# A change to a kernel

A Trainium2 kernel in raw Bass for eight cores. Each change is traced through the code before it is run; then its result is given, and at the end why.

## The inputs

From the reference program:

~~~python
kernel_name = 'mk_sandwich_d1_jaxref_1024_06d1b7'
~~~

The reference program's inputs, by name, type and shape, before any split over the cores:

~~~text
L0_attn_x: float32 [8, 2048, 1024]
L0_attn_in_proj_w: float32 [4096, 1024]
L0_attn_conv_w: float32 [2048, 1, 4]
L0_attn_conv_b: float32 [2048]
L0_attn_x_proj_w: float32 [33, 2048]
L0_attn_dt_proj_w: float32 [2048, 1]
L0_attn_dt_proj_b: float32 [2048]
L0_attn_A_log: float32 [2048, 16]
L0_attn_D: float32 [2048]
L0_attn_out_proj_w: float32 [1024, 2048]
L0_ffn_Wq: float32 [16, 1024, 64]
L0_ffn_Wk: float32 [16, 1024, 64]
L0_ffn_Wv: float32 [16, 8, 1024, 64]
L0_ffn_Wo: float32 [16, 8, 64, 1024]
L0_ffn_Wsel_v: float32 [16, 8, 1024]
L0_ffn_Wsel_o: float32 [16, 8, 1024]
L0_ffn_ln1_g: float32 [1024]
L0_ffn_ln1_b: float32 [1024]
L0_ffn_ln2_g: float32 [1024]
L0_ffn_ln2_b: float32 [1024]
L0_ffn_W1: float32 [1024, 4096]
L0_ffn_b1: float32 [4096]
L0_ffn_W2: float32 [4096, 1024]
L0_ffn_b2: float32 [1024]
~~~

## The kernel

This version passes the check below. Parts that the changes do not touch are left out, as marked.

~~~python
import numpy as np
import ml_dtypes
from contextlib import ExitStack
import concourse.bass as bass
import concourse.mybir as mybir
from concourse.bass_utils import run_bass_kernel_spmd
F32 = mybir.dt.float32
BF16 = mybir.dt.bfloat16
FP16 = mybir.dt.float16
AF = mybir.ActivationFunctionType
OP = mybir.AluOpType
AX = mybir.AxisListType
bf16 = ml_dtypes.bfloat16
S, D, DIN, NN = 2048, 1024, 2048, 16
ST, DC, KD = 16, 16, 8
TC, TW = 4, 512
HH, PP, EE, FF = 16, 64, 8, 4096
EPS = 1e-5
def _host_prep(inp):
# ... lines 20 to 24 left out
    aux["winp_x"] = t[:16].copy()
    aux["winp_z"] = t[16:].copy()
# ... lines 27 to 34 left out
    aux["alog"] = np.ascontiguousarray(
        alog.reshape(DC, 128, NN).transpose(1, 0, 2).reshape(128, DC * NN))
# ... lines 37 to 84 left out
def _build():
    nc = bass.Bass("TRN2", target_bir_lowering=False)
    def din(name, shape, dt=F32):
        return nc.dram_tensor(name, list(shape), dt, kind="ExternalInput").ap()
# ... lines 89 to 96 left out
    d_alog = din("alog", [128, DC * NN])
# ... lines 98 to 114 left out
    d_out = nc.dram_tensor("out", [S, D], F32, kind="ExternalOutput").ap()
    d_x1sp = nc.dram_tensor("x1_sp", [S, D], F32, kind="Internal").ap()
    d_xpd = nc.dram_tensor("xp_d", [65, S], BF16, kind="Internal").ap()
    d_asp = nc.dram_tensor("a_sp", [S, D], BF16, kind="Internal").ap()
    d_mhat = nc.dram_tensor("mhat_sp", [16, S], BF16, kind="Internal").ap()
    d_osp = nc.dram_tensor("o_sp", [16, 64, S], BF16, kind="Internal").ap()
    d_w1b = nc.dram_tensor("w1b", [32, 128, 1024], BF16, kind="Internal").ap()
# ... lines 122 to 127 stand in the diff
    ident_16 = nc.inline_tensor(np.eye(128, dtype=np.float16), name="ident16").ap()
    p2np = np.zeros((2, 128), dtype=bf16)
    p2np[0, :64] = 1
    p2np[1, 64:] = 1
# ... lines 132 to 138 left out
    sbt = lambda name, shape, dt: es.enter_context(nc.sbuf_tensor(name, list(shape), dt))
    c_convw = sbt("c_convw", [128, DC * 4], F32)
    c_convb = sbt("c_convb", [128, DC], F32)
    c_dskip = sbt("c_dskip", [128, DC], F32)
    c_dtw = sbt("c_dtw", [128, DC], F32)
    c_dtb = sbt("c_dtb", [128, DC], F32)
    c_A = sbt("c_A", [128, DC * NN], F32)
    c_id = sbt("c_id", [128, 128], BF16)
# ... lines 147 to 158 left out
    semn, cnt = {}, {}
    def mksem(*names):
        for n in names:
            semn[n] = es.enter_context(nc.semaphore(n))
            cnt[n] = 0
# ... lines 164 to 170 stand in the diff
        return cnt[name]
    def wge(eng, name, val):
        if val > 0:
            eng.wait_ge(semn[name], val)
    def dma(eng, qname, out, in_):
        eng.dma_start(out=out, in_=in_).then_inc(semn[qname], 16)
        cnt[qname] += 16
        return cnt[qname]
    def repl_ap(src_row_ap, width, off_elems=0, nparts=128):
        t0 = src_row_ap
        return bass.AP(t0.tensor, t0.offset + off_elems,
                       [[t0.ap[0][0], 1], [0, nparts], [1, width]])
    block = es.enter_context(nc.Block())
    @block.sync
    def _(sync):
        for dst, src in [(c_convw, d_convw), (c_convb, d_convb), (c_dskip, d_dskip),
                         (c_dtw, d_dtw), (c_dtb, d_dtb),
                         (c_id, ident_bf), (c_id16, ident_16), (c_p2, p2pat), (c_p16, p16pat),
                         (c_ones64, ones64), (c_b1, d_b1), (c_b2, d_b2row)]:
            dma(sync, "qc", dst[:], src)
    QS_CONST = cnt["qc"]
    @block.gpsimd
    def _(gp):
        dma(gp, "qga", c_A[:], d_alog)
    QG_ALOG = cnt["qga"]
    @block.scalar
    def _(s):
        wge(s, "qga", QG_ALOG)
        inc(s.activation(c_A[:], c_A[:], AF.Exp), "s")
    S_AEXP = cnt["s"]
    @block.vector
    def _(v):
        v.memset(c_eps[:], EPS)
        wge(v, "s", S_AEXP)
        inc(v.tensor_scalar(c_A[:], c_A[:], -1.0, None, op0=OP.mult), "v")
# ... lines 206 to 218 left out
    def _(sync):
        for g in range(4):
            buf = xga if g % 2 == 0 else xgb
            if g >= 2:
                wge(sync, "v", A_V0 + 3 * (g - 1))
            for i in range(4):
                sti = g * 4 + i
                dma(sync, "ax0" if g % 2 == 0 else "ax1", buf[:, i * D:(i + 1) * D],
                    d_x[sti * 128:(sti + 1) * 128, :])
    @block.vector
    def _(v):
        for g in range(4):
            buf = xga if g % 2 == 0 else xgb
            wge(v, "ax0" if g % 2 == 0 else "ax1", 16 * 4 * (g // 2 + 1))
            for i in range(4):
                last = v.tensor_reduce(stA["sum"][:, i:i + 1],
                                       buf[:, i * D:(i + 1) * D], axis=AX.X, op=OP.add)
# ... lines 236 to 238 left out
            for i in range(4):
                last = v.scalar_tensor_tensor(stA["var"][:, i:i + 1],
                                              stA["ssq"][:, i:i + 1], 1.0 / D,
                                              stA["m2"][:, i:i + 1],
                                              op0=OP.mult, op1=OP.subtract)
# ... lines 244 to 247 left out
            for i in range(4):
                last = v.tensor_scalar(xng[:, i * D:(i + 1) * D],
                                       buf[:, i * D:(i + 1) * D],
                                       stA["nm"][:, i:i + 1], stA["r"][:, i:i + 1],
                                       op0=OP.add, op1=OP.mult)
            inc(last, "v")
    @block.scalar
    def _(s):
        def evacA(g):
            wge(s, "t", A_T0 + g + 1)
            for j in range(8):
                last = s.copy(ln0T(j)[:, g * 512:(g + 1) * 512],
# ... lines 260 to 292 left out
    def _(t):
        wge(t, "qc", QS_CONST)
        for g in range(4):
            wge(t, "v", A_V0 + 3 * g + 3)
            if g >= 1:
                wge(t, "eps", A_E0 + g)
            for j in range(8):
                for i in range(4):
                    last = t.transpose(psT[:, (j * 4 + i) * 128:(j * 4 + i + 1) * 128],
                                       xng[:, i * D + j * 128: i * D + (j + 1) * 128],
                                       c_id[:])
            inc(last, "t")
# ... lines 305 to 309 left out
    sbb = lambda name, shape, dt: esSB.enter_context(nc.sbuf_tensor(name, list(shape), dt))
    wbufB = [sbb(f"wbufB{i}", [128, 1024], BF16) for i in range(2)]
    xsB = [sbb(f"xsB{i}", [128, 2051], F32) for i in range(2)]
    caccB = [sbb(f"caccB{i}", [128, 2048], F32) for i in range(2)]
    B_T0, B_S0, B_V0, B_E0 = (cnt["t"], cnt["s"], cnt["v"], cnt["eps"])
    @block.vector
    def _(v):
        v.memset(xsB[0][:, 0:3], 0.0)
        inc(v.memset(xsB[1][:, 0:3], 0.0), "v")
    B_VMEM = cnt["v"]
    @block.gpsimd
    def _(gp):
        wge(gp, "eps", A_EVAC_END)
        for m in range(16):
            if m >= 2:
                wge(gp, "t", B_T0 + m - 1)
            dma(gp, "bw0" if m % 2 == 0 else "bw1", wbufB[m % 2][:], d_winpx[m])
            dma(gp, "wzc", d_wzb[m], d_winpz[m])
    @block.tensor
    def _(t):
        for m in range(16):
            wge(t, "bw0" if m % 2 == 0 else "bw1", 16 * (m // 2 + 1))
            if m == 0:
                wge(t, "eps", A_EVAC_END)
            if m >= 2:
                wge(t, "eps", B_E0 + (m - 2) + 1)
            ps = psA if m % 2 == 0 else psB
            for n in range(4):
                for k in range(8):
                    last = t.matmul(ps[:, n * 512:(n + 1) * 512],
                                    wbufB[m % 2][:, k * 128:(k + 1) * 128],
                                    ln0T(k)[:, n * 512:(n + 1) * 512],
                                    start=(k == 0), stop=(k == 7))
            inc(last, "t")
    @block.scalar
    def _(s):
# ... lines 346 to 348 left out
        for m in range(16):
# ... lines 350 to 355 left out
            for n in range(4):
                last = s.copy(xsB[m % 2][:, 3 + n * 512: 3 + (n + 1) * 512],
# ... lines 358 to 364 left out
    def _(v):
        wge(v, "qc", QS_CONST)
        for m in range(16):
# ... lines 368 to 371 left out
            f = inc(v.tensor_scalar(ca[:], x0[:, 0:2048],
                                    c_convw[:, 4 * m: 4 * m + 1],
                                    c_convb[:, m:m + 1], op0=OP.mult, op1=OP.add), "vf")
            for kk in range(1, 4):
                wge(v, "vf", f)
                last = v.scalar_tensor_tensor(ca[:], x0[:, kk:kk + 2048],
                                              c_convw[:, 4 * m + kk: 4 * m + kk + 1],
                                              ca[:], op0=OP.mult, op1=OP.add)
                if kk < 3:
                    f = inc(last, "vf")
# ... lines 382 to 387 stand in the diff
        dma(gp, "qcx", xprojT_sb[:], d_xprojT)
    @block.tensor
    def _(t):
        wge(t, "qcx", 16)
        wge(t, "s", B_SILU_END)
        for n in range(4):
            ps = psA if n % 2 == 0 else psB
            if n == 0:
                wge(t, "eps", B_E0 + 16)
            if n >= 2:
                wge(t, "eps", C_E0 + (n - 2) + 1)
            for k in range(16):
                last = t.matmul(ps[0:65, 0:512],
                                xprojT_sb[:, k * 65:(k + 1) * 65],
                                xc_tile(k)[:, n * 512:(n + 1) * 512],
                                start=(k == 0), stop=(k == 15))
            inc(last, "t")
    @block.scalar
    def _(s):
        for n in range(4):
            wge(s, "t", C_T0 + n + 1)
            ps = psA if n % 2 == 0 else psB
            inc(s.copy(xp_sb[0:65, n * 512:(n + 1) * 512], ps[0:65, 0:512]), "eps")
    @block.sync
    def _(sync):
        for n in range(4):
            wge(sync, "eps", C_E0 + n + 1)
            dma(sync, "xps", d_xpd[:, n * 512:(n + 1) * 512],
                xp_sb[0:65, n * 512:(n + 1) * 512])
# ... lines 417 to 422 left out
    def _(t):
        wge(t, "eps", C_E0 + 4)
        for st in range(16):
            last = t.transpose(psBT[:, st * 16:(st + 1) * 16],
                               xp_sb[0:16, st * 128:(st + 1) * 128],
                               c_id[0:16, 0:16])
        inc(last, "t")
    @block.scalar
    def _(s):
        wge(s, "t", BT_T0 + 1)
        inc(s.copy(c_bT[:], psBT[:, 0:256]), "eps")
# ... lines 434 to 437 left out
    sbd = lambda name, shape, dt: esSD.enter_context(nc.sbuf_tensor(name, list(shape), dt))
    psD = lambda name, shape, dt: esSD.enter_context(nc.psum_tensor(name, list(shape), dt))
    NX, LAG, NH, NHC, NDA, NWO = 3, 8, 8, 4, 4, 4
    psX = psD("psX", [128, NX * TW], F32)
    psY = [psD(f"psY{i}", [128, TW], F32) for i in range(2)]
    psZ = psD("psZ", [128, TW], F32)
    psO = psD("psO", [128, 1024], F32)
    dtr_b = [sbd(f"dtr_b{i}", [128, TW], BF16) for i in range(2)]
    cb_sb = sbd("cb_sb", [128, NN * TW], BF16)
    diagB = [sbd(f"diagB{i}", [128, NN * 128], BF16) for i in range(8)]
    dtD = [sbd(f"dtD{i}", [128, TW], F32) for i in range(2)]
    daD = [sbd(f"daD{i}", [128, TW], F32) for i in range(NDA)]
    uD = [sbd(f"uD{i}", [128, TW], BF16) for i in range(2)]
# ... lines 451 to 456 stand in the diff
    woD = [sbd(f"woD{i}", [128, 1024], BF16) for i in range(NWO)]
    xrD = sbd("xrD", [128, D], F32)
    srcbD = sbd("srcbD", [128, D], BF16)
    bnD = sbd("bnD", [128, 12], F32)
    mvD = [sbd(f"mvD{i}", [128, 2], F32) for i in range(2)]
    lvD = [sbd(f"lvD{i}", [128, 1], F32) for i in range(2)]
    rD = [sbd(f"rD{i}", [128, 1], F32) for i in range(2)]
# ... lines 464 to 470 stand in the diff
    NTOK = TC * 4
    chunk = lambda di: slice((di // DC) * TW, (di // DC + 1) * TW)
    xch = lambda di: xc_tile(di % DC)[:, chunk(di)]
    OPQ, OPK = 60, 2
    ops = {}
    for i in range(NTOK - 4):
        base = (i // 4 + 1) * DC * NN + OPQ * (i % 4) + 20
        for k in range(16):
            ops.setdefault(base + OPK * k, []).append(("op", i, k))
        for nm, at in [("lnA", 33), ("xrm", 34), ("lnC", 36), ("lnD", 37), ("src", 39)]:
            ops.setdefault(base + at, []).append((nm, i, 0))
# ... lines 482 to 492 left out
    def op_pe(t, i, k):
        if k == 0:
# ... lines 495 to 497 left out
            if tail_buf(i) and j is None:
                wge(t, "scv", NG)
            if i % 4 == 0:
                wge(t, "gy", (i // 4 + 1) * DC)
# ... lines 502 to 508 left out
        inc(last, "ot")
    def stats_dve(v, src, b):
        v.bn_stats(bnD[:, 0:6], src[:, 0:512])
        wge(v, "vf", inc(v.bn_stats(bnD[:, 6:12], src[:, 512:1024]), "vf"))
# ... lines 513 to 519 left out
    def op_dve(v, nm, i):
        if nm == "lnA":
            wge(v, "ot", 16 * (i + 1))
            stats_dve(v, pso(i), 0)
        elif nm == "lnC":
            wge(v, "lns", 2 * i + 1)
            inc(v.scalar_tensor_tensor(xrt(i), pso(i), rD[0][:, 0:1], xrt(i),
                                       op0=OP.mult, op1=OP.add), "ln")
# ... lines 528 to 532 left out
    def op_act(s, nm, i):
# ... lines 534 to 538 left out
        elif nm == "src":
# ... lines 540 to 543 left out
            rstd_act(s, 1)
            inc(s.activation(srct(i), xrt(i), AF.Identity, scale=rD[1][:, 0:1],
                             bias=nmD[1][:, 0:1]), "lns")
    def dt_act(s, di):
# ... lines 548 to 561 stand in the diff
            wge(s, "gy", di - 1)
        inc(s.activation(szD[di % 2][:], psZ[:], AF.Silu), "szs")
    def ut_act(s, di):
        wge(s, "ut", di + 1)
# ... lines 566 to 578 stand in the diff
                            start=True, stop=True)
        inc(last, "ut")
    def z_pe(t, di):
        wge(t, "ute", di + 1)
        wge(t, f"wz{di % 2}", 16 * (di // 2 + 1))
        for k in range(8):
# ... lines 585 to 606 stand in the diff
    @block.vector
    def _(v):
# ... lines 609 to 623 stand in the diff
                        op_dve(v, nm, i)
                wge(v, "da", g + 1)
# ... lines 626 to 636 stand in the diff
                                         hcol[:, c0:c0 + 1],
                                         op0=OP.mult, op1=OP.add), "scv")
        for i in range(NTOK - 4, NTOK):
            for nm in ["lnA", "lnC", "lnD"]:
                op_dve(v, nm, i)
    @block.scalar
    def _(s):
        wge(s, "qc", QS_CONST)
# ... lines 645 to 651 stand in the diff
            if n == 1 and di + 1 < NDI:
                if (di + 1) % DC == 0:
                    tc1 = (di + 1) // DC
                    wge(s, f"dtr{tc1 % 2}", 16 * (tc1 // 2 + 1))
# ... lines 656 to 665 stand in the diff
            if n == 0:
                wge(s, "dts", di + 1)
            if g >= NDA:
                wge(s, "scv", g - NDA + 1)
            dc = di % DC
            inc(s.activation(daD[g % NDA][:], dtD[di % 2][:], AF.Exp,
                             scale=c_A[:, dc * NN + n: dc * NN + n + 1]), "da")
        for i in range(NTOK - 4, NTOK):
            for nm in ["xrm", "src"]:
                op_act(s, nm, i)
    @block.tensor
    def _(t):
        wge(t, "eps", BT_DONE)
        wge(t, "qc", QS_CONST)
        ut_pe(t, 0)
        for g in range(NG + LAG):
            di, n = g // NN, g % NN
            if g < NG:
                tc = di // DC
                if g % (DC * NN) == 0:
                    wge(t, "dg", 32 * (tc + 1))
                if n == 0:
                    wge(t, "ute", di + 1)
                if g >= NX:
                    wge(t, "scv", g - NX + 1)
# ... lines 691 to 696 left out
                inc(last, "bx")
                if n == 1:
                    z_pe(t, di)
                if n == 11 and di + 1 < NDI:
                    ut_pe(t, di + 1)
            gl = g - LAG
# ... lines 703 to 714 stand in the diff
                if nm == "op":
                    op_pe(t, i, k)
        for i in range(NTOK - 4, NTOK):
            for k in range(16):
                op_pe(t, i, k)
    @block.gpsimd
    def _(gp):
        def diag_gp(tc, sb, n2):
# ... lines 723 to 725 left out
            idb = bass.AP(c_id[:].tensor, c_id[:].offset, [c_id[:].ap[0], [0, 2], [1, 128]])
            bcol = bass.AP(c_bT[:].tensor, c_bT[:].offset + blk * 16 + n2 * 2,
                           [c_bT[:].ap[0], [1, 2], [0, 128]])
            inc(gp.tensor_tensor(o, idb, bcol, op=OP.mult), "dg")
        wge(gp, "qc", QS_CONST)
# ... lines 731 to 735 left out
        for p in range(NG // 2):
            tc = p // (DC * 8)
            if p % (DC * 8) == 0:
                if p == 0:
                    todo = ([("c", d_woutb[k], d_woutT[k]) for k in range(16)]
                            + [("pc", d_wob[4 * k:4 * k + 4], d_wo[4 * k:4 * k + 4])
                               for k in range(16)]
                            + [("pc", d_w1b[4 * k:4 * k + 4], d_w1[4 * k:4 * k + 4])
                               for k in range(8)]
                            + [("pc", d_w2b[4 * k:4 * k + 4], d_w2[4 * k:4 * k + 4])
                               for k in range(8)])
# ... lines 747 to 752 stand in the diff
                wge(gp, "ysp", p - NHC + 1)
            s0 = (2 * p) % NH
            inc(gp.tensor_tensor(hcD[p % NHC][:], h_band[:, s0 * TW:(s0 + 2) * TW],
                                 cb_sb[:, (p % 8) * 2 * TW:(p % 8 + 1) * 2 * TW],
                                 op=OP.mult), "hp")
# ... lines 758 to 760 left out
            if p % 8 == 5 and todo:
                q, o, i_ = todo.pop(0)
                if q == "c":
                    dma(gp, "woc", o, i_)
                else:
                    dma(gp, "pc", o, i_)
    @block.sync
    def _(sync):
        wge(sync, "xps", C_XP_DONE)
        def dtr_ld(tc):
            if tc >= 2:
                wge(sync, "dts", (tc - 1) * DC)
            dma(sync, f"dtr{tc % 2}", dtr_b[tc % 2][:],
                repl_ap(d_xpd[64:65, :], TW, off_elems=tc * TW))
        def cb_ld(tc, p):
            if tc >= 1:
                wge(sync, "hp", tc * DC * 8 - 8 + p + 1)
            r = d_xpd[32 + 2 * p:33 + 2 * p, :]
            dma(sync, CBS[p], cb_sb[:, p * 2 * TW:(p + 1) * 2 * TW].rearrange(
                "p (n w) -> p n w", n=2),
                bass.AP(r.tensor, r.offset + tc * TW,
                        [[0, 128], [S, 2], [1, TW]]))
        def wz_ld(di):
            if di >= 2:
# ... lines 785 to 790 stand in the diff
            if x < 16:
                wge(sync, "woc", 16 * 16)
            dma(sync, WOS[x % NWO], woD[x % NWO][:], d_woutb[x % 16])
        def xr_ld(i):
            j = prev_user(i)
            if j is not None:
# ... lines 797 to 803 stand in the diff
            wge(sync, "ln", 3 * i + 2)
            dma(sync, f"sx{i % 2}", d_x1sp[i * 128:(i + 1) * 128, :], xrt(i))
        def src_st(i):
            wge(sync, "lns", 2 * i + 2)
            dma(sync, f"ssr{i % 2}", d_srcsp[i * 128:(i + 1) * 128, :], srct(i))
        ev = []
        def at(key, fn, *args):
            ev.append((key, len(ev), fn, args))
        opg = {(i, k): g for g, l in ops.items() for nm, i, k in l if nm == "op"}
        for i in range(NTOK - 4, NTOK):
            for k in range(16):
                opg[(i, k)] = NG + 40 + (i - NTOK + 4) * 40 + 2 * k
        for tc in range(TC):
            at(tc * 256 - 200, dtr_ld, tc)
            for p in range(8):
# ... lines 819 to 824 stand in the diff
                prev = opg[((x - NWO) // 16, (x - NWO) % 16)] if x >= NWO else 0
                at(max(prev + 1, opg[(i, k)] - 40), wo_ld, x)
            l0 = opg[(i, 15)]
            at(l0 - 12, xr_ld, i)
            at(l0 + 8, x1_st, i)
            at(l0 + 11, src_st, i)
        for _, _, fn, args in sorted(ev, key=lambda e: (e[0], e[1])):
# ... lines 832 to 834 left out
    mksem("mh", "hr", "os0", "os1", "eq", "eqr", "eq0", "eq1", "eq2", "eq3", "fw0", "fw1", "hq", "oq0", "oq1", "po0", "po1", "ow0", "ow1",
# ... lines 836 to 846 left out
    srcre = [esEs.enter_context(nc.sbuf_tensor(f"srcreE{i}", [128, 2 * D], BF16))
# ... lines 848 to 850 left out
    def _(gp):
        wge(gp, "ot", 256)
        wge(gp, "ssr0", cnt["ssr0"])
        wge(gp, "ssr1", cnt["ssr1"])
        for st in range(16):
            if st >= 4:
                wge(gp, "s", E_S0 + st - 3)
            dma(gp, f"eq{st % 4}", srcre[(st // 2) % 2][:, (st % 2) * D:(st % 2 + 1) * D],
                d_srcsp[st * 128:(st + 1) * 128, :])
    @block.tensor
    def _(t):
        for st in range(16):
            wge(t, f"eq{st % 4}", 16 * (st // 4 + 1))
            if st >= 2:
                wge(t, "s", E_S0 + st - 1)
            src = srcre[(st // 2) % 2][:, (st % 2) * D:(st % 2 + 1) * D]
            half = (st % 2) * 1024
            for j in range(8):
                last = t.transpose(psE[:, half + j * 128: half + (j + 1) * 128],
                                   src[:, j * 128:(j + 1) * 128], c_id[:])
            inc(last, "t")
    @block.scalar
    def _(s):
        for st in range(16):
            wge(s, "t", E_T0 + st + 1)
            half = (st % 2) * 1024
            dst = bass.AP(act_a[:].tensor, act_a[:].offset + st * 128,
                          [act_a[:].ap[0], [S, 8], [1, 128]])
            inc(s.copy(dst, psE[:, half:half + 1024].rearrange(
                "p (j c) -> p j c", j=8)), "s")
# ... lines 881 to 890 left out
    def _(gp):
        wge(gp, "ot", 256)
        wge(gp, "t", F_T0)
        dma(gp, "qcx", wselF[0][:], d_wsel[0])
        dma(gp, "qcx", wselF[1][:], d_wsel[1])
        for m in range(16):
            if m >= 2:
                wge(gp, "t", F_T0 + 2 * (m - 1))
            QG_QK[m] = dma(gp, "fw0" if m % 2 == 0 else "fw1", wqkF[m % 2][:], d_wqk[m])
# ... lines 900 to 917 left out
    def _(s):
        for m in range(16):
            for half in range(2):
                hm = 2 * m + half
                wge(s, "t", F_T0 + hm + 1)
                for n in range(2):
                    nn = half * 2 + n
                    ps = psF1[:, (half * 2 + n) * 512:(half * 2 + n + 1) * 512]
                    last = s.copy(role(m)[:, nn * 512:(nn + 1) * 512], ps)
                inc(last, "s")
# ... lines 928 to 934 left out
    def _(sync):
        wge(sync, "t", F_T0)
        dma(sync, "eqr", cosR[:], d_cosr)
        dma(sync, "eqr", sinR[:], d_sinr)
# ... lines 939 to 941 left out
    def _(v):
        wge(v, "eqr", R_EQ)
        wge(v, "s", F_QK_EVAC)
        for ri, (a, b2) in enumerate([(0, 2), (1, 3), (4, 6), (5, 7)]):
            if ri >= 1:
                wge(v, "v", F2_VB + ri)
            inc(v.tensor_tensor(rsc[0][:], role(a), cosR[:], op=OP.mult), "vf")
            inc(v.tensor_tensor(rsc[1][:], role(a), sinR[:], op=OP.mult), "vf")
            f3 = inc(v.tensor_tensor(rsc[2][:], role(b2), sinR[:], op=OP.mult), "vf")
            wge(v, "vf", f3)
            f4 = inc(v.tensor_tensor(role(a), rsc[0][:], rsc[2][:], op=OP.subtract), "vf")
            wge(v, "vf", f4)
            f5 = inc(v.tensor_tensor(rsc[0][:], role(b2), cosR[:], op=OP.mult), "vf")
            wge(v, "vf", f5)
            inc(v.tensor_tensor(role(b2), rsc[1][:], rsc[0][:], op=OP.add), "v")
# ... lines 957 to 976 left out
    def _(t):
        wge(t, "qcx", G_QCX)
        for m in range(2):
            for n in range(4):
                ps = psF2[:, (n % 2) * 512:(n % 2) * 512 + 512]
                if 4 * m + n >= 2:
                    wge(t, "s", G_S0 + 4 * m + n - 1)
                for k in range(8):
                    last = t.matmul(ps, wselF[m][:, k * 128:(k + 1) * 128],
                                    srcT(k)[:, n * 512:(n + 1) * 512],
                                    start=(k == 0), stop=(k == 7))
                inc(last, "t")
    @block.scalar
    def _(s):
        wge(s, "v", F_ROPE_V)
        for m in range(2):
            gl = glv_f if m == 0 else glo_f
            sg = sgv_f if m == 0 else sgo_f
            for n in range(4):
                wge(s, "t", G_T0 + 4 * m + n + 1)
                ps = psF2[:, (n % 2) * 512:(n % 2) * 512 + 512]
                s.copy(gl[:, n * 512:(n + 1) * 512], ps)
                inc(s.activation(sg[:, n * 512:(n + 1) * 512], ps, AF.Sigmoid), "s")
# ... lines 1000 to 1002 left out
    def _(t):
        wge(t, "s", G_SEL_EVAC)
        rr = 0
        for srcten in [glv_f, glo_f, sgv_f]:
            for blk in range(2):
                if rr >= 2:
                    wge(t, "s", GT_S0 + rr - 1)
                half = (rr % 2) * 1024
                for i in range(8):
                    st = blk * 8 + i
                    last = t.transpose(psE[:, half + i * 128: half + (i + 1) * 128],
                                       srcten[:, st * 128:(st + 1) * 128], c_id[:])
                inc(last, "t")
                rr += 1
    @block.scalar
    def _(s):
        rr = 0
        for dstten in [glv_tm, glo_tm, sgv_tm]:
            for blk in range(2):
                wge(s, "t", GT_T0 + rr + 1)
                half = (rr % 2) * 1024
                inc(s.copy(dstten[:, blk * 1024:(blk + 1) * 1024],
                           psE[:, half:half + 1024]), "s")
                rr += 1
# ... lines 1027 to 1031 left out
    def _(v):
        wge(v, "s", GT_SEV)
        for (glt, mout) in [(glv_tm, None), (glo_tm, mo_tm)]:
            f1 = inc(v.tensor_reduce(gm1[:], g3(glt[:]), axis=AX.X, op=OP.max), "vf")
            wge(v, "vf", f1)
            m1b = bass.AP(gm1[:].tensor, gm1[:].offset,
# ... lines 1038 to 1040 left out
            f3 = inc(v.scalar_tensor_tensor(gsc[:], gsc[:], -1e30, glt[:],
                                            op0=OP.mult, op1=OP.add), "vf")
# ... lines 1043 to 1045 left out
            m2b = bass.AP(gm2[:].tensor, gm2[:].offset,
                          [gm2[:].ap[0], [1, 256], [0, 8]])
            if mout is None:
                f5 = inc(v.tensor_tensor(g3(gsc[:]), g3(glt[:]), m2b, op=OP.is_ge), "vf")
                wge(v, "vf", f5)
                inc(v.tensor_tensor(gv_tm[:], gsc[:], sgv_tm[:], op=OP.mult), "v")
# ... lines 1052 to 1056 left out
    def _(t):
        wge(t, "v", TK_V_END)
        for blk in range(2):
            if blk >= 2:
                wge(t, "s", MT_S0 + blk - 1)
            half = (blk % 2) * 1024
            for i in range(8):
                st = blk * 8 + i
                last = t.transpose(psE[:, half + i * 128: half + (i + 1) * 128],
                                   mo_tm[:, st * 128:(st + 1) * 128], c_id[:])
            inc(last, "t")
    @block.scalar
    def _(s):
        for blk in range(2):
            wge(s, "t", MT_T0 + blk + 1)
            half = (blk % 2) * 1024
            inc(s.copy(mo_f[:, blk * 1024:(blk + 1) * 1024],
                       psE[:, half:half + 1024]), "s")
    MT_SEV = cnt["s"]
    @block.vector
    def _(v):
        wge(v, "s", MT_SEV)
        inc(v.tensor_tensor(gvo_f[:], sgo_f[:], mo_f[:], op=OP.mult), "v")
    GVO_DONE = cnt["v"]
    esG.close()
    PC_ALL = cnt["pc"]
# ... lines 1083 to 1101 left out
    def _(sync):
        wge(sync, "v", GVO_DONE)
        for i in range(6):
            dma(sync, "eq", c_pat[i][:], pats[i].ap())
# ... lines 1106 to 1112 left out
        for i, (r, _) in enumerate(nrm_q):
# ... lines 1114 to 1118 left out
        for j, (r, _) in enumerate(nrm_k):
# ... lines 1120 to 1124 left out
        last = s.activation(nmk[0:16, :], nmk[0:16, :], AF.Ln)
        wge(s, "sf", inc(last, "sf"))
        last = s.activation(nmk[0:16, :], nmk[0:16, :], AF.Copy, scale=0.5)
# ... lines 1128 to 1131 left out
    def _(t):
        wge(t, "eq", N_EQ)
        for i, (r, pat) in enumerate(nrm_q + nrm_k):
            wge(t, "s", N_S0 + i + 1 + (1 if i >= 8 else 0))
            first, laststep = (i % 8 == 0), (i % 8 == 7)
            for n in range(4):
                out = bass.AP(psF1[:].tensor, psF1[:].offset + n * 512,
                              [[psF1[:].ap[0][0], 16], [1, 512]])
                last = t.matmul(out, c_pat[pat][:], sq_t[i % 2][:, n * 512:(n + 1) * 512],
                                start=first, stop=laststep)
            inc(last, "t")
    @block.vector
    def _(v):
        wge(v, "t", N_T0 + 16)
        inc(v.tensor_reduce(nmk[0:16, :], psF1[0:16, :], axis=AX.X, op=OP.max), "v")
        wge(v, "s", N_S0 + 18)
        inc(v.tensor_scalar(sq_t[0][0:16, :], nrm[32:48, :], -1.0, None,
                            op0=OP.mult), "v")
    N_MHAT_V = cnt["v"]
    @block.sync
    def _(sync):
        wge(sync, "v", N_MHAT_V)
        dma(sync, "mh", d_mhat, sq_t[0][0:16, :])
# ... lines 1155 to 1167 left out
    mksem("gt", "gs", "gl", "gv2", "og", "ov")
# ... lines 1169 to 1174 left out
    gtsc = lambda h, qc, grp: GT_H * h + 16 + 9 * qc + grp + 1
    gtav = lambda h, qc: GT_H * h + 16 + 9 * qc + 9
    gvg = lambda h, st: GV_H * h + st + 1
    gvo = lambda h, qc: GV_H * h + 16 + qc + 1
    gli = lambda h, qc: NQC * h + qc + 1
# ... lines 1180 to 1184 left out
    def _(gp):
# ... lines 1186 to 1199 left out
        for h in range(16):
            for qc in range(NQC):
                u = h * NQC + qc
                wge(gp, "gl", gli(h, qc))
# ... lines 1204 to 1206 left out
                OQ_TICK[h][qc] = dma(gp, "oq0" if u % 2 == 0 else "oq1",
# ... lines 1208 to 1213 left out
    def _(sync):
        wge(sync, "v", N_MHAT_V)
        wge(sync, "mh", 16)
        def o_spill(h):
            for qc in range(NQC):
                u = h * NQC + qc
                wge(sync, "gv2", G2_V0 + gvo(h, qc))
                OSP_TICK[u] = dma(sync, "os0" if u % 2 == 0 else "os1",
                                  d_osp[h, :, qc * QCW:(qc + 1) * QCW],
                                  ost2[u % 2][:])
        for h in range(16):
# ... lines 1225 to 1232 left out
            for (srt, r0, d0, nr) in src_q:
                dma(sync, "hq", qT_aug[d0:d0 + nr, :],
                    bass.AP(srt.tensor, srt.offset + r0 * srt.ap[0][0],
                            [[srt.ap[0][0], nr], [1, S]]))
            dma(sync, "hq", qT_aug[64:65, :], d_mhat[h:h + 1, :])
            for (srt, r0, d0, nr) in src_k:
                dma(sync, "hq", kT_aug[d0:d0 + nr, :],
                    bass.AP(srt.tensor, srt.offset + r0 * srt.ap[0][0],
# ... lines 1241 to 1246 left out
    def _(v):
        wge(v, "mh", 16)
        v.memset(kT_aug[64:65, :], 1.0)
        inc(v.memset(v_aug[:].rearrange("p (t c) -> p t c", c=66)[:, :, 64:65], 1.0),
            "v")
    G_ONES_V = cnt["v"]
    @block.tensor
    def _(t):
        wge(t, "v", G_ONES_V)
        for h in range(16):
# ... lines 1257 to 1271 left out
            for qc in range(NQC):
                for grp in range(8):
                    gq = 8 * qc + grp
# ... lines 1275 to 1324 left out
    def _(v):
        wge(v, "s", GT_SEV)
        for h in range(16):
            if h >= 1:
                wge(v, "gt", G2_T0 + GT_H * h)
            for st in range(16):
# ... lines 1331 to 1341 left out
                with nc.allow_low_precision(reason="8-term expert sum, fp32 internal"):
                    vgr[0] = inc(v.tensor_reduce(v_aug[:, st * 66: st * 66 + 64],
                                        vg.rearrange("p (a e) -> p a e", e=8),
                                        axis=AX.X, op=OP.add), "gv2")
            for qc in range(NQC):
                u = h * NQC + qc
                wge(v, "gt", G2_T0 + gtav(h, qc))
                wge(v, "oq0" if u % 2 == 0 else "oq1", OQ_TICK[h][qc])
                if u >= 2:
                    wge(v, "os0" if u % 2 == 0 else "os1", OSP_TICK[u - 2])
                po64 = bass.AP(psF2[:].tensor, psF2[:].offset + (qc % 2) * 512,
                               [[psF2[:].ap[0][0], 64], [1, QCW]])
                inc(v.tensor_tensor(ost2[u % 2][:], po64, rlb[u % 2][:],
                                    op=OP.mult), "gv2")
    G_HEADS_V = cnt["gv2"]
    esH1.close()
    mksem("e2v", "e2s", "e2t", "e3s", "ht", "hs", "hv", "ar", "xr2",
# ... lines 1359 to 1362 left out
    pairst = lambda slot: bass.AP(xc_a[:].tensor, xc_a[:].offset + 9 * HW2 + slot * S,
# ... lines 1364 to 1384 left out
    def _(gp):
        wge(gp, "pc", PC_ALL)
# ... lines 1387 to 1408 left out
    def _(sync):
# ... lines 1410 to 1418 left out
        for sh in range(2):
            for u in range(64):
                g = sh * 64 + u
                h, pr = u // 4, u % 4
                if pr == 0:
# ... lines 1424 to 1426 left out
                    dma(sync, "hq", bass.AP(ostack.tensor, ostack.offset,
                                            [[ostack.ap[0][0], 64], [1, HW2]]), srcap)
                    dma(sync, "hq", bass.AP(ostack.tensor,
                                            ostack.offset + 64 * ostack.ap[0][0],
# ... lines 1431 to 1434 left out
                PO_TICK[sh][u] = dma(
                    sync, "po0" if g % 2 == 0 else "po1", pairst(g % 2),
                    bass.AP(gvo_f[:].tensor,
                            gvo_f[:].offset + (h * 8 + 2 * pr) * gvo_f[:].ap[0][0],
                            [[gvo_f[:].ap[0][0], 2], [1, S]]))
    @block.tensor
    def _(t):
        wge(t, "gv2", G_HEADS_V)
        for sh in range(2):
            for r in range(8):
                for ui in range(8):
# ... lines 1446 to 1453 left out
                    for n in range(2):
                        last = t.matmul(
                            psF2[:, n * 512:(n + 1) * 512], c_p2[:],
                            bass.AP(pst.tensor,
                                    pst.offset + sh * HW2 + n * 512,
# ... lines 1459 to 1480 left out
    def epi_v(v, i):
# ... lines 1482 to 1485 left out
        inc(v.tensor_tensor(acc, acc, srcrl[b][:], op=OP.add), "e2v")
# ... lines 1487 to 1489 left out
        inc(v.tensor_reduce(epO["sum"][:, b:b + 1], acc, axis=AX.X,
                            op=OP.add), "e2v")
        wge(v, "e2s", 3 * i + 2)
        inc(v.scalar_tensor_tensor(epO["var"][:, b:b + 1],
                                   epO["ssq"][:, b:b + 1], 1.0 / D,
                                   epO["m2"][:, b:b + 1],
                                   op0=OP.mult, op1=OP.subtract), "e2v")
# ... lines 1497 to 1500 left out
        fmn = inc(v.tensor_scalar(sjunk[:], acc, epO["nm"][:, b:b + 1],
                                  epO["r"][:, b:b + 1],
                                  op0=OP.add, op1=OP.mult), "vf")
        wge(v, "vf", fmn)
        fg = inc(v.tensor_tensor(sjunk[:], sjunk[:], g1b[:], op=OP.mult), "vf")
        wge(v, "vf", fg)
        last = v.tensor_tensor(aln_tm[i % 8][:], sjunk[:], b1b[:], op=OP.add)
# ... lines 1508 to 1510 left out
    def _(v):
        wge(v, "hq2", 32)
        for sh in range(2):
            for r in range(8):
                for ui in range(8):
# ... lines 1516 to 1522 left out
                    inc(v.tensor_tensor(o2sl(ui)[:, :], ostack[:, :],
                                        psF2[:], op=OP.mult), "ov")
                for st8 in range(8):
# ... lines 1526 to 1532 left out
                    if r == 0:
                        inc(v.tensor_scalar(acc, ps, 1.0, None, op0=OP.mult), "ov")
                    else:
                        inc(v.tensor_tensor(acc, acc, ps, op=OP.add), "ov")
            for s8 in range(8):
                epi_v(v, sh * 8 + s8)
    def epi_aevac(s, j):
        wge(s, "e2t", j + 1)
        half = (j % 2) * 1024
        dst = bass.AP(act_a[:].tensor, act_a[:].offset + j * 128,
                      [act_a[:].ap[0], [S, 8], [1, 128]])
        inc(s.copy(dst, psE[:, half:half + 1024].rearrange(
# ... lines 1545 to 1568 left out
    def _(t):
        wge(t, "ov", ovO2(127))
        for i in range(16):
            wge(t, "e2v", 5 * i + 4)
            if i >= 2:
                wge(t, "e3s", i - 1)
            half = (i % 2) * 1024
            for j in range(8):
                last = t.transpose(psE[:, half + j * 128: half + (j + 1) * 128],
                                   aln_tm[i % 8][:, j * 128:(j + 1) * 128], c_id[:])
            inc(last, "e2t")
# ... lines 1580 to 1604 left out
    def _(gp):
        for sh in range(2):
            for r in range(4):
                ri = sh * 4 + r
                if ri == 0:
                    wge(gp, "og", ogSt(1, 7, 7))
                else:
                    wge(gp, "ht", htW2(*( (ri - 1) // 4, (ri - 1) % 4, 1, 3)))
                for m in range(8):
                    dma(gp, "hw0", w1sl(m)[:, :], d_w1b[r * 8 + m])
                HW_TICK[ri] = cnt["hw0"]
    HQ2_MARK = {}
    @block.sync
    def _(sync):
        wge(sync, "e2t", 16)
        dma(sync, "hq2", b2b[:], repl_ap(d_b2r, D))
        HQ2_MARK["b2b"] = cnt["hq2"]
        dma(sync, "hq2", g2b[:], repl_ap(d_lng2, D))
        dma(sync, "hq2", b2gb[:], repl_ap(d_lnb2, D))
        HQ2_MARK["all"] = cnt["hq2"]
# ... lines 1625 to 1688 left out
        last = s.activation(epH["lv"][:, b:b + 1], epH["var"][:, b:b + 1],
                            AF.Ln, bias=c_eps[:])
# ... lines 1691 to 1701 left out
        last = s.activation(epH["lv2"][:, b:b + 1], epH["var2"][:, b:b + 1],
                            AF.Ln, bias=c_eps[:])
# ... lines 1704 to 1707 left out
    def _(s):
        wge(s, "pc", PC_ALL)
# ... lines 1710 to 1729 left out
    def epi_f2v(v, i):
# ... lines 1731 to 1734 left out
        inc(v.tensor_tensor(slot, slot, arl[b][:], op=OP.add), "f2v")
# ... lines 1736 to 1738 left out
        inc(v.tensor_reduce(epH["sum"][:, b:b + 1], slot, axis=AX.X,
                            op=OP.add), "f2v")
        wge(v, "f2s", 6 * i + 2)
        inc(v.scalar_tensor_tensor(epH["var"][:, b:b + 1],
                                   epH["ssq"][:, b:b + 1], 1.0 / D,
                                   epH["m2"][:, b:b + 1],
                                   op0=OP.mult, op1=OP.subtract), "f2v")
        wge(v, "f2s", 6 * i + 3)
        fmn = inc(v.tensor_scalar(sjunk[:], slot, epH["nm"][:, b:b + 1],
                                  epH["r"][:, b:b + 1],
                                  op0=OP.add, op1=OP.mult), "vf")
        wge(v, "vf", fmn)
        fg = inc(v.tensor_tensor(sjunk[:], sjunk[:], g2b[:], op=OP.mult), "vf")
        wge(v, "vf", fg)
        fb = inc(v.tensor_tensor(sjunk[:], sjunk[:], b2gb[:], op=OP.add), "vf")
        wge(v, "vf", fb)
        inc(v.tensor_reduce(epH["sum2"][:, b:b + 1], sjunk[:], axis=AX.X,
                            op=OP.add), "f2v")
        wge(v, "f2s", 6 * i + 5)
        inc(v.scalar_tensor_tensor(epH["var2"][:, b:b + 1],
                                   epH["ssq2"][:, b:b + 1], 1.0 / D,
                                   epH["m22"][:, b:b + 1],
                                   op0=OP.mult, op1=OP.subtract), "f2v")
# ... lines 1762 to 1765 left out
        fo = inc(v.tensor_scalar(outb[b][:], sjunk[:], epH["nm2"][:, b:b + 1],
                                 epH["r2"][:, b:b + 1],
                                 op0=OP.add, op1=OP.mult), "vf")
        wge(v, "vf", fo)
        wge(v, "xr2", X1_TICK[i])
        inc(v.tensor_tensor(outb[b][:], outb[b][:], x1rl[b][:], op=OP.add),
# ... lines 1772 to 1774 left out
    def _(v):
# ... lines 1776 to 1778 left out
        for sh in range(2):
            for r in range(4):
                for sc in range(2):
                    for stl in range(4):
# ... lines 1783 to 1786 left out
                        if r == 0:
# ... lines 1788 to 1790 left out
                            inc(v.tensor_tensor(slot, ps, b2b[:], op=OP.add), "hv")
                        else:
                            inc(v.tensor_tensor(slot, slot, ps, op=OP.add), "hv")
            for s8 in range(8):
                epi_f2v(v, sh * 8 + s8)
    @block.sync
# ... lines 1797 to 1803 stand in the diff
            wge(sync, nm, cnt[nm])
        wge(sync, "f2v", cnt["f2v"])
    esH.close()
    esE.close()
# ... lines 1808 to 1819 left out
~~~

## The check

Each version is built for the chip and then run in the instruction-level simulator with its race detector on. The run must end, and the outputs must be finite and agree with the reference within bounds. A version can fail by a data race, a semaphore race, a deadlock, NaN or inf, wrong values, a read of memory that it has not written, or a refusal by the build. The simulator fills memory that was never written with NaN and refuses most reads of bytes that still belong to an earlier tile. The race detector takes semaphore waits and drains, with what follows from them, as order. Queue order serves between TensorE's matmuls and transposes, except in the row-tile case below; on another engine it does not order a compute instruction's write after an earlier compute instruction's read, whatever the distance. It also counts as data races, when nothing orders them, two engines on one PSUM bank and 32-partition quadrant, reads included; two matmuls from different row tiles of one tiling mode into one bank and quadrant; and two Pool instructions in which different Q7 cores both read or both write the same 16 partitions, the cores being counted from each operand's start partition. A wait on an engine's compute instruction covers its earlier compute instructions. Most reads of SBUF or PSUM bytes last written under another tensor's name are refused, padding included.

## Change 1, to the kernel above

~~~diff
--- before.py
+++ after.py
@@ -122,6 +122,7 @@
     d_w2b = nc.dram_tensor("w2b", [32, 128, 1024], BF16, kind="Internal").ap()
     d_wzb = nc.dram_tensor("wzb", [16, 128, 1024], BF16, kind="Internal").ap()
     d_woutb = nc.dram_tensor("woutb", [16, 128, 1024], BF16, kind="Internal").ap()
+    d_dd = nc.dram_tensor("dd_sp", [16, 128, 384], BF16, kind="Internal").ap()
     d_wob = nc.dram_tensor("wob", [64, 128, 1024], BF16, kind="Internal").ap()
     d_srcsp = nc.dram_tensor("src_sp", [S, D], BF16, kind="Internal").ap()
     ident_bf = nc.inline_tensor(np.eye(128, dtype=bf16), name="identbf").ap()
@@ -164,7 +165,7 @@
     mksem("qc", "qga", "qcx", "ax0", "ax1", "bw0", "bw1", "gb",
           "wz0", "wz1", "wo0", "wo1", "wo2", "xps", "sx0", "sx1",
           "t", "v", "s", "eps", "vf", "sf",
-          "dts", "da", "scv", "zt", "szs", "gy", "ot", "wzc", "woc", "pc")
+          "dts", "da", "scv", "zt", "szs", "gy", "ot", "wzc", "woc", "pc", "ddw", "ddv")
     def inc(inst, name, k=1):
         inst.then_inc(semn[name], k)
         cnt[name] += k
@@ -382,6 +383,31 @@
             inc(last, "v")
     xprojT_sb = sbb("xprojT_sb", [128, 16 * 65], BF16)
     xp_sb = sbb("xp_sb", [128, S], BF16)
+    dpart = [sbb(f"dpart{j}", [128, DC], BF16) for j in range(3)]
+    dres = [sbb(f"dres{j}", [128, DC], F32) for j in range(2)]
+    ddA = sbb("ddA", [128, DC * 384], BF16)
+    @block.gpsimd
+    def _(gp):
+        wge(gp, "qc", QS_CONST)
+        src = c_dskip[:]
+        for j in range(3):
+            wge(gp, "ddv", inc(gp.tensor_copy(dpart[j][:], src), "ddv"))
+            if j < 2:
+                wge(gp, "ddv", inc(gp.tensor_tensor(dres[j][:], src, dpart[j][:],
+                                                    op=OP.subtract), "ddv"))
+                src = dres[j][:]
+        for j in range(3):
+            o = ddA[:].rearrange("p (d j c) -> p d j c", d=DC, j=3)[:, :, j, :]
+            idb = bass.AP(c_id[:].tensor, c_id[:].offset, [c_id[:].ap[0], [0, DC], [1, 128]])
+            dcol = bass.AP(dpart[j][:].tensor, dpart[j][:].offset,
+                           [dpart[j][:].ap[0], [1, DC], [0, 128]])
+            inc(gp.tensor_tensor(o, idb, dcol, op=OP.mult), "ddv")
+    DDV = cnt["ddv"]
+    @block.sync
+    def _(sync):
+        wge(sync, "ddv", DDV)
+        dma(sync, "ddw", d_dd.rearrange("d p c -> p d c"),
+            ddA[:].rearrange("p (d c) -> p d c", d=DC))
     C_T0, C_E0 = cnt["t"], cnt["eps"]
     @block.gpsimd
     def _(gp):
@@ -451,6 +477,7 @@
     uT = [sbd(f"uT{i}", [128, TW], BF16) for i in range(2)]
     h_band = sbd("h_band", [128, NH * TW], FP16)
     hcD = [sbd(f"hcD{i}", [128, 2 * TW], FP16) for i in range(NHC)]
+    ddD = [sbd(f"ddD{i}", [128, 384], BF16) for i in range(2)]
     szD = [sbd(f"szD{i}", [128, TW], BF16) for i in range(2)]
     hcol = sbd("hcol", [128, DC * NN], F32)
     wzD = [sbd(f"wzD{i}", [128, 1024], BF16) for i in range(2)]
@@ -464,7 +491,7 @@
     nmD = [sbd(f"nmD{i}", [128, 1], F32) for i in range(2)]
     CBS = [f"cb{p}" for p in range(8)]
     WOS = [f"wo{i}" for i in range(NWO)]
-    mksem("dtr0", "dtr1", "ln2", "bx", "hp", "ysp", "uu", "ut", "ute", "y1s", "dg", "hz",
+    mksem("dtr0", "dtr1", "dd0", "dd1", "bx", "hp", "ysp", "uu", "ut", "ute", "sk", "dg", "hz",
           "ssr0", "ssr1", "xr0", "xr1", "ln", "lns", *CBS, "wo3")
     NDI = TC * DC
     NG = NDI * NN
@@ -548,14 +575,11 @@
         dt = dtD[di % 2]
         if di >= 2:
             wge(s, "da", (di - 1) * NN)
+            wge(s, "uu", di - 1)
         wge(s, "sf", inc(s.activation(dt[:], dtr_b[(di // DC) % 2][:], AF.Exp,
                                       scale=c_dtw[:, di % DC:di % DC + 1],
                                       bias=c_dtb[:, di % DC:di % DC + 1]), "sf"))
         inc(s.activation(dt[:], dt[:], AF.Ln, bias=1.0), "dts")
-    def dtps_act(s, di):
-        wge(s, "dts", di + 1)
-        wge(s, "szs", di)
-        inc(s.copy(psZ[:], dtD[di % 2][:]), "ln2")
     def silu_act(s, di):
         wge(s, "zt", di + 1)
         if di >= 2:
@@ -566,13 +590,15 @@
         if di >= 2:
             wge(s, "bx", (di - 1) * NN)
         inc(s.copy(uT[di % 2][:], psZ[:]), "ute")
-    def u_dve(v, di):
-        wge(v, "ln2", di + 1)
+    def u_gp(gp, di):
+        wge(gp, "dts", di + 1)
         if di >= 2:
-            wge(v, "ut", di - 1)
-        inc(v.tensor_tensor(uD[di % 2][:], xch(di), psZ[:], op=OP.mult), "uu")
+            wge(gp, "ut", di - 1)
+        inc(gp.tensor_tensor(uD[di % 2][:], xch(di), dtD[di % 2][:], op=OP.mult), "uu")
     def ut_pe(t, di):
         wge(t, "uu", di + 1)
+        if di >= 1:
+            wge(t, "szs", di)
         for sb in range(4):
             last = t.matmul(psZ[:, sb * 128:(sb + 1) * 128],
                             uD[di % 2][:, sb * 128:(sb + 1) * 128], c_id[:],
@@ -585,22 +611,25 @@
             last = t.matmul(psZ[:], wzD[di % 2][:, k * 128:(k + 1) * 128],
                             ln0T(k)[:, chunk(di)], start=(k == 0), stop=(k == 7))
         inc(last, "zt")
-    def y_dve(v, di, part):
-        if part == 0:
-            wge(v, "ysp", 8 * (di + 1))
-            inc(v.scalar_tensor_tensor(psY[di % 2][:], xch(di),
-                                       c_dskip[:, di % DC:di % DC + 1], psY[di % 2][:],
-                                       op0=OP.mult, op1=OP.add), "y1s")
-        else:
-            wge(v, "y1s", di + 1)
-            wge(v, "szs", di + 1)
-            inc(v.tensor_tensor(xch(di), szD[di % 2][:], psY[di % 2][:], op=OP.mult), "gy")
-    def carry_dve(v, g4):
-        wge(v, "scv", g4)
+    def skip_pe(t, di):
+        if di >= 2:
+            wge(t, "gy", di - 1)
+        wge(t, f"dd{di % 2}", 16 * (di // 2 + 1))
+        for j in range(3):
+            last = t.matmul(psY[di % 2][:], ddD[di % 2][:, j * 128:(j + 1) * 128],
+                            xch(di), start=(j == 0), stop=False)
+        inc(last, "sk")
+    def y_dve(v, di):
+        wge(v, "ysp", 8 * (di + 1))
+        wge(v, "szs", di + 1)
+        inc(v.tensor_tensor(xch(di), szD[di % 2][:], psY[di % 2][:], op=OP.mult), "gy")
+    NCARRY = (NG - DC * NN) // 4
+    def carry_act(s, g4):
+        wge(s, "scv", g4)
         n0 = (g4 - 4) % NN
         dc = ((g4 - 4) // NN) % DC
         s0 = (g4 - 4) % NH
-        inc(v.tensor_copy(
+        inc(s.copy(
             hcol[:, dc * NN + n0:dc * NN + n0 + 4],
             h_band[:].rearrange("p (n w) -> p n w", n=NH)[:, s0:s0 + 4, TW - 1:TW]
             .squeeze(2)), "hz")
@@ -609,15 +638,10 @@
         wge(v, "eps", BT_DONE)
         wge(v, "qc", QS_CONST)
         inc(v.memset(hcol[:], 0.0), "hz")
-        u_dve(v, 0)
         for g in range(NG + 14):
             di, n = g // NN, g % NN
-            if g % 4 == 1 and 5 <= g <= NG:
-                carry_dve(v, g - 1)
-            if n == 8 and di + 1 < NDI:
-                u_dve(v, di + 1)
-            if n in (12, 13) and di >= 1:
-                y_dve(v, di - 1, n - 12)
+            if n == 12 and di >= 1:
+                y_dve(v, di - 1)
             if g < NG:
                 for nm, i, k in ops.get(g, []):
                     if nm != "op":
@@ -626,11 +650,8 @@
                 wge(v, "bx", g + 1)
                 if g >= NH:
                     wge(v, "hp", (g - NH) // 2 + 1)
+                    wge(v, "hz", 1 + min((g - NH) // 4 + 1, NCARRY))
                 c0 = (di % DC) * NN + n
-                if di < DC:
-                    wge(v, "hz", 1)
-                else:
-                    wge(v, "hz", 1 + (((di - DC) * NN + n) // 4 + 1))
                 inc(v.tensor_tensor_scan(h_band[:, (g % NH) * TW:(g % NH + 1) * TW],
                                          daD[g % NDA][:],
                                          psX[:, (g % NX) * TW:(g % NX + 1) * TW],
@@ -645,7 +666,6 @@
         wge(s, "v", V_ADONE)
         wge(s, "dtr0", 16)
         dt_act(s, 0)
-        dtps_act(s, 0)
         ut_act(s, 0)
         for g in range(NG):
             di, n = g // NN, g % NN
@@ -656,10 +676,10 @@
                 dt_act(s, di + 1)
             if n == 5:
                 silu_act(s, di)
-            if n == 7 and di + 1 < NDI:
-                dtps_act(s, di + 1)
             if n == 14 and di + 1 < NDI:
                 ut_act(s, di + 1)
+            if g % 4 == 3 and 4 <= g - 3 <= 4 * NCARRY:
+                carry_act(s, g - 3)
             for nm, i, k in ops.get(g, []):
                 if nm != "op":
                     op_act(s, nm, i)
@@ -703,12 +723,12 @@
             if gl >= 0 and gl % 2 == 1:
                 dl, p = gl // NN, gl // 2
                 wge(t, "hp", p + 1)
-                if p % 8 == 0 and dl >= 2:
-                    wge(t, "gy", dl - 1)
+                if p % 8 == 0:
+                    skip_pe(t, dl)
                 for j in range(2):
                     last = t.matmul(psY[dl % 2][:], c_id16[:],
                                     hcD[p % NHC][:, j * TW:(j + 1) * TW],
-                                    start=(p % 8 == 0 and j == 0),
+                                    start=False,
                                     stop=(p % 8 == 7 and j == 1))
                 inc(last, "ysp")
             for nm, i, k in ops.get(g, []):
@@ -747,6 +767,10 @@
                 pieces = [(tc + 1, sb, n2) for n2 in range(8) for sb in range(4)]
                 if tc >= 1:
                     wge(gp, "bx", tc * DC * NN)
+            if p == 0:
+                u_gp(gp, 0)
+            if p % 8 == 2 and p // 8 + 1 < NDI:
+                u_gp(gp, p // 8 + 1)
             wge(gp, f"cb{p % 8}", 16 * (tc + 1))
             wge(gp, "scv", 2 * p + 2)
             if p >= NHC:
@@ -785,6 +809,11 @@
                 wge(sync, "zt", di - 1)
             wge(sync, "wzc", 16 * 16)
             dma(sync, f"wz{di % 2}", wzD[di % 2][:], d_wzb[di % DC])
+        def dd_ld(di):
+            if di >= 2:
+                wge(sync, "sk", di - 1)
+            wge(sync, "ddw", 16)
+            dma(sync, f"dd{di % 2}", ddD[di % 2][:], d_dd[di % DC])
         def wo_ld(x):
             if x >= NWO:
                 wge(sync, "ot", x - NWO + 1)
@@ -797,7 +826,6 @@
                 wge(sync, f"sx{j % 2}", 16 * (j // 2 + 1))
                 wge(sync, "lns", 2 * j + 2)
             elif tail_buf(i):
-                wge(sync, "hz", NG // 4)
                 wge(sync, "hp", NG // 2)
             dma(sync, f"xr{i % 2}", xrt(i), d_x[i * 128:(i + 1) * 128, :])
         def x1_st(i):
@@ -819,6 +847,7 @@
                 at(tc * 256 - 16 + 2 * p + 4 if tc else -150 + p, cb_ld, tc, p)
         for di in range(NDI):
             at((di - 2) * 16 + 4 if di >= 2 else -160 + di, wz_ld, di)
+            at((di - 2) * 16 + 12 if di >= 2 else -140 + di, dd_ld, di)
         for i in range(NTOK):
             for k in range(16):
                 x = i * 16 + k
@@ -1797,7 +1826,7 @@
     def _(sync):
         for nm in ["qc", "qga", "qcx", "ax0", "ax1", "bw0", "bw1",
                    "wz0", "wz1", *WOS, *CBS, "xps", "sx0", "sx1", "dtr0", "dtr1",
-                   "ssr0", "ssr1", "xr0", "xr1", "wzc", "woc",
+                   "ssr0", "ssr1", "xr0", "xr1", "wzc", "woc", "ddw", "dd0", "dd1",
                    "eq", "fw0", "fw1", "hq", "oq0", "oq1", "po0", "po1",
                    "ow0", "ow1", "hw0", "hw1", "hq2", "ar", "xr2", "asp",
                    "outq0", "outq1", "pc", "hr"]:
~~~

### Trace

1. The diff, in order.
- New DRAM `d_dd`, [16,128,384] BF16.
- New semaphores `ddw`, `ddv`.
- Phase B/C: `dpart` x3, `dres` x2 and `ddA` in the `sbb` scope. Pool splits `c_dskip` into three bf16 parts and builds diagonals, and sync stores `ddA` to `d_dd`.
- `ddD` x2 in the `sbd` scope.
- `mksem`: `ln2` and `y1s` go; `dd0`, `dd1`, `sk` come.
- `dt_act` gains a `uu` wait, and `dtps_act` goes.
- `u_dve` becomes `u_gp`, reading `dtD` instead of `psZ`. `ut_pe` gains a `szs` wait.
- `y_dve` becomes a single multiply, and `skip_pe` opens the `psY` group.
- `carry_dve` becomes `carry_act`, with `NCARRY`.
- The DVE loop loses `u_dve`, the carry and two `hz` waits, and gains one `hz` wait inside `if g >= NH`.
- The ACT loop gains the carry, and the PE loop calls `skip_pe` with `start=False` after it.
- The Pool loop calls `u_gp`.
- Sync gains `dd_ld`; the tail `xr_ld` loses an `hz` wait; the final drain gains names.

2. The Pool split. Each `tensor_copy` and subtract is followed by a `ddv` wait on its own count, so `dpart[0]` is complete before `dres[0]`, and so on. The three multiplies write disjoint 128-column pieces of every 384-column block and read completed `dpart` values. All operands are SBUF and start at the same partition, so the cores agree. `c_dskip` and `c_id` arrive under `qc`, waited first. Sync waits `DDV`, which covers the multiplies. The store has three dims with partitions intact on the SBUF side. Values are sound.

3. u on Pool. `u_gp(0)` waits `dts` 1, which ACT posts after `dt_act(0)`, needing only `dtr0` and `v`. No cycle appears at the start. For di=2, `u_gp` waits `ut` 1, so `ut_pe(0)` has read `uD[0]`. `dt_act(2)` waits `da` 16 and `uu` 1, so both readers of `dtD[0]` are finished. Is `xch(di)` overwritten too early? `y_dve(di)` waits `ysp` 8(di+1), and PE reached that only after `ut_pe(di)` waited `uu` di+1. This closes.

4. `psZ`. Its users are now ut, the `ute` copy, z and silu. `ut_pe(1)` waits `szs` 1, so silu(0) has read the bank. `z_pe(di)` waits `ute` di+1. The order is complete.

5. `psY`. `skip_pe(dl)` runs at p%8==0. For dl=2 it waits `gy` 1, so `y_dve(0)` is finished with `psY[0]`. Its first matmul has `start=True` over 512 fp32 columns, one bank, and the following two plus the 16 identity matmuls accumulate. `ddD` reuse: `dd_ld(2)` waits `sk` 1, and `dd0` counts 16(di//2+1). bf16 followed by fp16 operands in one fp32 group does not alter accumulation.

6. Carry. At g=7 ACT runs `carry_act(4)`: it waits `scv` 4 and copies slots 0..3. At g=11, g4=8 gives slots 4..7. DVE at g=8 waits `hz` 1+min(1,192)=2, the first carry; at g=12 it waits 3. NCARRY=(1024-256)/4=192 and the last carry has g4=768 at g=771. At g=256 the scan reads `hcol` column 0 and waits `hz` 1+63=64, well past carry 1. At g=1023 the wait is 193, covering scan 767's carry. Could ACT stall? `carry_act(g-3)` needs `scv` g-3, which the `daD` reuse wait at the same g also needs. Recycling holds.

7. The removed `hz` waits. The old loop had `if di < DC: wge(v, "hz", 1)`, so every first-chunk scan waited for the zeroing `inc(v.memset(hcol[:], 0.0), "hz")`. Now the wait stands only under `if g >= NH`, NH=8. What orders the memset before scan 0, which reads `hcol[:, c0:c0+1]` as its initial value?

8. Test at g=0. After the memset DVE executes `wge da 1`, `wge bx 1`, then the scan. `n == 12` is false, and `ops` starts at key 276. `da` 1 comes from ACT after `dt_act(0)`, `ut_act(0)` and its first Exp. ACT's waits are `qc`, `v` V_ADONE (an earlier DVE count), `dtr0`, its own `sf`, `ut`, `dts`. `ut` goes back through PE to `uu`, then Pool to `dts`. None waits on `hz` or on any DVE instruction after the memset. The printed PE waits before `bx` 1 are `eps`, `qc`, `dg`, `ute`; six lines there are left out. The only semaphore the memset raises is `hz`, and no printed wait takes it before g=8; a later DVE count first exists with scan 0's own `scv`.

9. So scan 0 reads column 0 written by the preceding DVE instruction, with no completion wait. The same holds at g=1 and g=2. At g=3, `bx` 4 needs `scv` 1 (NX=3), which covers the memset. The Trainium skill's VectorE page says the pipeline drain does not make a same-engine read-after-write safe, and that a [P,1] value used as the next op's per-partition scalar is read stale when no semaphore lies between. The waits that do lie between are not tied to the memset, so nothing orders the pair.

10. The store of `ddA`, a second place. `ddA` lies in the `sbb` scope, and the phase D tensors come from a later scope. Who waits for `ddw` before phase D writes? Only `dd_ld`, on sync, at key -140, after `dtr_ld` (-200), `wz_ld` (-160) and the first `cb_ld`s; Pool, ACT and DVE do not wait on it. If phase D reuses those bytes, its writes may be unordered with that DMA's reads. The scope's close and the addresses are not printed, so this stays possible rather than shown.

11. Other places. The `hz` wait removed from the tail `xr_ld` is met by `hp` NG//2, which implies every scan and hence the carries each scan waited for. Operands are legal: Pool touches SBUF only, the ACT carry is SBUF to SBUF, and `y_dve` has one PSUM input.

12. Weighing. The first-chunk `hcol` read has no order on any schedule and comes at the first scan; the `ddA` store is a possible further race of the same class. No cycle and no illegal operand was found, and the arithmetic is sound. The forecast is a data race on `hcol` between the memset and the scan at g=0.

Verdict before the run: it fails with a data race (chance of passing: 7 in 100).

### Result

The version failed with a data race.

~~~text
RaceCondition: Single-core race (core 0)
READ(hcol) without proper synchronization with prior op WRITE(hcol) which is DVE instruction #117, but this READ is only synchronized with DVE instructions through #116.
Prior Instruction I-1452 : DVE Memset out=[dt.float32@hcol_set:[[256, 128], [1, 256]]] mode=Const constant=0  update:S[hz]++1
Current Instruction I-1455 : DVE TensorScalarPtr out=[dt.float16@h_band_set:[[4096, 128], [1, 512]]] in=[dt.float32@daD0_set:[[512, 128], [1, 512]], dt.float32@hcol_set:[[256, 128], [1, 1]], dt.float32@psX_set:[[1536, 128], [1, 512]]] op0=AluOpType.mult reverse0=False op1=AluOpType.add reverse1=False apply_transpose=False is_tensor_scalar_addr=False is_scalar_tensor_tensor=True is_tensor_tensor_scan=True negate_second_output=False  update:S[scv]++1
~~~

## Trying a fix

Steps 7 to 9 found this fault: DVE #117 is their memset, I-1452, and the scan I-1455, waiting only through #116, is their scan 0. The memset needs an `hz` wait before the loop. Step 10's possible slip, an unawaited `ddw` before phase D writes, is mended too.

~~~diff
--- before.py
+++ after.py
@@ -638,5 +638,6 @@
         wge(v, "eps", BT_DONE)
         wge(v, "qc", QS_CONST)
-        inc(v.memset(hcol[:], 0.0), "hz")
+        wge(v, "ddw", 16)
+        wge(v, "hz", inc(v.memset(hcol[:], 0.0), "hz"))
         for g in range(NG + 14):
             di, n = g // NN, g % NN
@@ -749,4 +750,5 @@
             inc(gp.tensor_tensor(o, idb, bcol, op=OP.mult), "dg")
         wge(gp, "qc", QS_CONST)
+        wge(gp, "ddw", 16)
         wge(gp, "eps", BT_DONE)
         for n2 in range(8):
@@ -792,4 +794,5 @@
     def _(sync):
         wge(sync, "xps", C_XP_DONE)
+        wge(sync, "ddw", 16)
         def dtr_ld(tc):
             if tc >= 2:
~~~

`inc` returns 1 for the memset, so DVE waits for the zeroed `hcol` before any scan; ACT's carries raise `hz` only after scans. The `ddw` waits need one store issued earlier on sync, whose `ddv` count comes from an earlier Pool block, so no cycle arises. ACT inherits the order through `dtr0`. Left-out lines and a later fault in the skip or tail path, which the first message hid, remain the risk. Chance of passing: 82 in 100.

The patched version passed the check.

The run confirms that the `hz` wait cures the fault; the patched version was not run on a chip. The three `ddw` waits were tested only together with it and rest on a guess at left-out scope closes and addresses, so they may add unneeded order between the `ddA` store and phase D's Pool, DVE and sync work. "before the loop" is one place; a wait inside it, before scan 0, would also serve.

## Why change 1 failed

The rule that decides the case is the check's: on DVE, waits and drains make order, and a preceding place in the queue does not. The Trainium skill's VectorE page agrees for a same-engine read-after-write. Before the change, `wge(v, "hz", 1)` under `if di < DC` protected every first-chunk scan.

Whether a chip would read stale data is unclear and was not run: the measured stale case had no semaphore between two consecutive ops, while here the `da` and `bx` chains probably give the memset time to finish, though nothing guarantees it.

The trace in hindsight. The forecast was right, for the real cause. Steps 7 and 8 decided it, and step 9 bounds the exposure correctly: `bx` 4 needs `scv` 1, so g=3 is covered.

Two lists are short: step 3 says `dts` 1 needs only `dtr0` and `v`, while ACT also waits `qc` and its own `sf`, and step 8's list of PE waits leaves out the `uu` 1 of `ut_pe(t, 0)`, which the same step follows to Pool. None of these leads to the memset. Step 8 also noted six left-out PE lines; the message confirms that no order came from there.

Step 10 rested on a scope close and addresses that are not printed, and said so. The patched version adds `ddw` waits on DVE, Pool and sync, so its pass does not show whether the `ddA` store was a race without them. The failing run reported only the `hcol` pair, which does not settle it either.

To carry over. When a per-iteration wait is merged or moved under a narrower condition, check what it ordered in the iterations now excluded, here a DVE memset read by the first scan on the same engine.
